# A change to a kernel

A Trainium2 kernel in raw Bass. Each change is traced through the code before it is run; then its result is given, and at the end why.

## The inputs

From the reference program:

~~~python
kernel_name = 'mk_flamingo_gated_d1_seqx_r4_4e9aef'
~~~

The reference program's inputs, by name, type and shape:

~~~text
x: float32 [8, 256, 256]
ctx_1024: float32 [8, 256, 256]
g_xattn: float32 [1]
g_ffn: float32 [1]
L0_xattn_Wq: float32 [256, 256]
L0_xattn_bq: float32 [256]
L0_xattn_Wk: float32 [256, 256]
L0_xattn_bk: float32 [256]
L0_xattn_Wv: float32 [256, 256]
L0_xattn_bv: float32 [256]
L0_xattn_Wo: float32 [256, 256]
L0_xattn_bo: float32 [256]
L0_ffn_cn_w1: float32 [256, 256]
L0_ffn_cn_b1: float32 [256]
L0_ffn_cn_w2: float32 [256, 128]
L0_ffn_cn_b2: float32 [128]
L0_ffn_cn_w3: float32 [128, 64]
L0_ffn_cn_b3: float32 [64]
L0_ffn_cn_w4: float32 [64, 1]
L0_ffn_cn_b4: float32 [1]
L0_ffn_gc_w1: float32 [256, 128]
L0_ffn_gc_b1: float32 [128]
L0_ffn_gc_w2: float32 [128, 64]
L0_ffn_gc_b2: float32 [64]
L0_ffn_gc_w3: float32 [64, 1]
L0_ffn_gc_b3: float32 [1]
L0_ffn_adaptive_range: float32 [1]
~~~

## The kernel

This version passes the check below. Parts that the changes do not touch are left out, as marked.

~~~python
import concourse.bass as bass
from concourse import mybir
from contextlib import ExitStack
FP32 = mybir.dt.float32
F32R = mybir.dt.float32r
ALU = mybir.AluOpType
ACT = mybir.ActivationFunctionType
AX = mybir.AxisListType
P = 128
B, S, D = 8, 256, 256
H = 16
DK = D // H
C = D // P
TC = S // P
HC = H // C
G = H // 4
SLOT = 32
GROUP_ROWS = 64
PARTS = 4
WARM = 18
MAX_ROWS = (GROUP_ROWS - 5, GROUP_ROWS - 1)
RING = 3
# ... lines 23 to 25 left out
PAIRS = B // 2
# ... lines 27 to 33 left out
class At:
    def __init__(self, base):
        self.base, self.u, self.ring = base, base % 2, base % RING
    def n(self):
        return self.base
    def back(self, n):
        return At(self.base - n)
    def count(self, per, more):
        return per * self.base + more
    def count_of_parity(self, per):
        return per * (self.base // 2 + 1)
    def count_stacked(self, o):
        uses = self.base // RING
        return STACKED * (uses + 1) + (16 * uses if o == 0 else 0)
class Step:
    def __init__(self, base):
        self.base = base
    def batch(self, stage):
        lag = STAGES.index(stage)
        if not 0 <= self.base - lag < B:
            return None
        return At(self.base - lag)
def run_steps(step):
    for s in range(1, LAST + 1):
        step(Step(s))
def build(nc, x, ctx_in, g_xattn, g_ffn, wq, bq, wk, bk, wv, bv, wo, bo,
          w1, b1, w2, b2, w3, b3, w4, b4, gw1, gb1, gw2, gb2, gw3, gb3, arange, out):
    with ExitStack() as stack:
        def sb(name, shape, dt=FP32):
            return stack.enter_context(nc.sbuf_tensor(name, shape, dt))
        def sem(name):
            return stack.enter_context(nc.semaphore(name))
        stacks_at = -(-nc.sbuf_base // 32) * 32
        sb("stacks", [P, 2 * RING, HC, S])
        place = lambda name, i, shape, dt: nc.alloc_sbuf_tensor_at(name, shape, dt, offset=stacks_at + i * HC * S * 4)
        q_st = [place(f"q_st{u}", 2 * u, [P, HC, S], F32R) for u in range(RING)]
        k_st = [place(f"k_st{u}", 2 * u + 1, [P, HC, S], F32R) for u in range(RING)]
        xr = place("xr", 0, [P, B, TC, D], FP32)
        mixed = place("mixed", 2, [P, PAIRS, TP, D], FP32)
        tw = place("tw", 4, [P, B, TC, D], FP32)
        uv_2 = sb("uv_2", [P, TP, 2 * D])
        ident = sb("ident", [P, P])
        ones = sb("ones", [P, P])
        zeros = sb("zeros", [2, S])
# ... lines 78 to 84 stand in the diff
        w3_sb = sb("w3_sb", [P, 64])
        w4_col = sb("w4_col", [P, 2])
        uv_hi = sb("uv_hi", [P, C, 2 * D], F32R)
        uv_lo = sb("uv_lo", [P, C, 2 * D], F32R)
# ... lines 89 to 92 left out
        bqk = sb("bqk", [P, 2, C])
        bv_col = sb("bv_col", [P, C])
        bo_bc = sb("bo_bc", [P, D])
# ... lines 96 to 102 left out
        half_b = sb("half_b", [P, 2])
        sign = sb("sign", [P, 2])
        gain = sb("gain", [P, 3])
# ... lines 106 to 112 stand in the diff
        rstd = sb("rstd", [P, TC])
        ct_hi, ct_lo = (sb(f"ct_{part}", [P, 2, C, S], F32R) for part in ("hi", "lo"))
        q_hi = sb("q_hi", [P, 2, C, S], F32R)
        q_lo = sb("q_lo", [P, 2, C, S], F32R)
        k_hi = sb("k_hi", [P, 2, C, S], F32R)
        k_lo = sb("k_lo", [P, 2, C, S], F32R)
        v_sl = sb("v_sl", [P, 2, TC, H, SLOT])
        neg_max = sb("neg_max", [P, 2, C, HC // 2, TC])
        max_parts = sb("max_parts", [P, 2, 2, C, HC // 2, TC], F32R)
        max_t = [sb(f"max_t{half}", [2 * HC * TC, P], F32R) for half in range(2)]
        probs = sb("probs", [P, 4, 4, S])
        o_t = sb("o_t", [P, 2, G, S])
        o_n = sb("o_n", [P, TC, D])
        x_b = sb("x_b", [P, TC, D])
        x2n = sb("x2n", [P, TC, D])
        ot_hi, ot_lo = (sb(f"ot_{part}", [P, C, S], F32R) for part in ("hi", "lo"))
# ... lines 129 to 131 left out
        x2 = sb("x2", [P, B, TC, D])
# ... lines 133 to 137 left out
        uv_0 = sb("uv_0", [P, TP, 2 * D])
# ... lines 139 to 147 left out
        x_parts = [[t[:, c, :, :] for c in range(C)] for t in (q_hi, q_lo, k_hi, k_lo)]
        x_hi, x_lo = x_parts[0::2], x_parts[1::2]
        tz = sb("tz", [P, UNITS, 2, TC])
        coup = sb("coup", [P, UNITS, 2, TC])
        minus_c1 = sb("minus_c1", [P, PAIRS, 2, TC])
# ... lines 153 to 160 stand in the diff
        base_c = sb("base_c", [P, B])
        bank = [stack.enter_context(nc.psum_tensor(f"bank{i}", [P, 512], FP32)) for i in range(8)]
        st_bank, s1_bank, pv_bank, misc = bank[0:2], bank[2:4], bank[4], bank[5:8]
        l1_bank, uv_bank, l2_bank, gl_bank, l3_bank, l4_bank = bank[0:2], bank[2:4], bank[4], bank[5], bank[6], bank[7]
        names = """ident_done half_neg_done params_in gates_in small_in bias_in w_tp_ready w_t_copied tanh_done
            prep_done gates_ready w4_zeroed ones_done v_zeroed v_ones aggr_done rstd_added rstd_done xn_done
            c_tp_ready ct_hi_done x_tp_ready x_t_copied
            k_ready k_hi_done k_lo_done q_ready q_hi_done q_lo_done v_ready v_done
            s1_ready s1_maxed max_hi_done max_parts_done max_tp_ready max_t_copied
            st_ready exp_done pv_done o_t_copied o_tp_ready rden_done o_normed o_nt_ready o_nt_copied
# ... lines 171 to 177 stand in the diff
        stacked = [[sem(f"stacked{u}{o}") for o in range(C)] for u in range(RING)]
        max_stored = [sem(f"max_stored{half}") for half in range(2)]
        weight_in = [sem(f"weight_in{i}") for i in range(4)]
        k_ones = [sem(f"k_ones{u}") for u in range(RING)]
        q_zeroed = [sem(f"q_zeroed{u}") for u in range(RING)]
        zeros_done = sem("zeros_done")
        stored = sem("stored")
        wq_copied = sem("wq_copied")
# ... lines 186 to 188 left out
        (ident_done, half_neg_done, params_in, gates_in, small_in, bias_in, w_tp_ready, w_t_copied, tanh_done,
         prep_done, gates_ready, w4_zeroed, ones_done, v_zeroed, v_ones, aggr_done, rstd_added, rstd_done, xn_done,
         c_tp_ready, ct_hi_done, x_tp_ready, x_t_copied,
         k_ready, k_hi_done, k_lo_done, q_ready, q_hi_done, q_lo_done, v_ready, v_done,
         s1_ready, s1_maxed, max_hi_done, max_parts_done, max_tp_ready, max_t_copied,
         st_ready, exp_done, pv_done, o_t_copied, o_tp_ready, rden_done, o_normed, o_nt_ready, o_nt_copied,
# ... lines 195 to 205 stand in the diff
            return next(m for m in range(3) if any(u[0] == use for u in USES[m]))
        def free_bank(pe, st, use):
            m = bank_of(use)
            order = USES[m]
            i = [u[0] for u in order].index(use)
            for back in range(1, 3 * len(order)):
                name, stage, signal, per, more = order[(i - back) % len(order)]
                at = Step(st.base + (i - back) // len(order)).batch(stage)
# ... lines 214 to 216 left out
            return misc[m]
        def max_bank(at, use):
            return misc[1] if use == "max0" and at.base == B - 1 else misc[bank_of(use)]
        def projected(at, use, c):
            return st_bank["qk".index(use)] if at.base == 0 and c == 1 else misc[bank_of(use)]
        def max_psum(b, j, i):
            return st_bank[i] if b.base == 0 and j % 2 else s1_bank[i]
        def uv_psum(n):
            return misc[2] if n < TP else uv_bank[n % 2]
        weight_bank = [pv_bank, misc[0], pv_bank, misc[0]]
        def flat(x):
            return x[:, :, :].rearrange("p c n -> p (c n)")
        def weight_columns(part, w):
            return part[:, w // 2, :, :].rearrange("p c n -> p (c n)")
# ... lines 231 to 233 left out
        def factor(b, i, t):
            return coef[:, b // 2, i, b % 2, t:t + 1]
        block = stack.enter_context(nc.Block())
        @block.sync
        def _(sp):
# ... lines 239 to 245 left out
            def stack_part(at, stack, i, part, o):
                sp.dma_start(stack[at.ring][i:P:PARTS, o * HC // 2:(o + 1) * HC // 2, :].bitcast(FP32),
                             part[:, at.u, o, :].bitcast(FP32)).then_inc(stacked[at.ring][o], 16)
            def stack_queries(at, blocks):
                if 0 in blocks:
                    if at.base < RING:
                        sp.wait_ge(q_zeroed[at.ring], 1)
                    else:
                        sp.wait_ge(st_ready, at.back(RING).count(16, 16))
                        sp.wait_ge(zeros_done, 1)
# ... lines 256 to 263 stand in the diff
            def stack_keys(at, blocks):
                if at.base < RING:
# ... lines 266 to 274 stand in the diff
            def store_max(at, half):
                sp.wait_ge(max_t_copied, at.count(2, half + 1))
                for i in range(2):
                    sp.dma_start(q_st[at.ring][MAX_ROWS[i]:P:GROUP_ROWS, half * (HC // 2):(half + 1) * (HC // 2), :].bitcast(FP32),
                                 max_t[half][i * HC * TC:(i + 1) * HC * TC, :].bitcast(FP32)).then_inc(max_stored[half], 16)
# ... lines 280 to 290 left out
            def load_params():
                sp.dma_start(w1_sb[:, :, :], w1.rearrange("(c p) i -> p c i", p=P)).then_inc(params_in, 16)
                sp.dma_start(w2_sb[:, :, :], w2.rearrange("(c p) i -> p c i", p=P)).then_inc(params_in, 16)
                sp.dma_start(w3_sb[:, :], w3).then_inc(params_in, 16)
                sp.dma_start(gw1_sb[:, :, :], gw1.rearrange("(c p) i -> p c i", p=P)).then_inc(params_in, 16)
# ... lines 296 to 303 stand in the diff
                if c:
                    store_max(c, 1)
                if st.base == 1:
                    stack_queries(At(1), (0,))
                    stack_keys(At(1), (0,))
                    store_max(b, 0)
                    stack_queries(At(1), (1,))
                    stack_keys(At(1), (1,))
                    load(At(3))
# ... lines 313 to 320 stand in the diff
                    load_params()
            run_steps(step)
# ... lines 323 to 331 left out
        def _(pool):
# ... lines 333 to 339 left out
            nc.gpsimd.memset(q_st[0][:, :, :].bitcast(FP32), 0.0).then_inc(q_zeroed[0], 1)
            def load_small(pairs, done):
                for dst, src in pairs:
                    pool.dma_start(dst, src, allow_slow_non_contiguous=True).then_inc(done, 16)
            def fill_second():
                nc.gpsimd.memset(q_st[1][:, :, :].bitcast(FP32), 0.0).then_inc(q_zeroed[1], 1)
                nc.gpsimd.memset(k_st[1][:, :, :].bitcast(FP32), 1.0).then_inc(k_ones[1], 1)
# ... lines 347 to 351 left out
                for ci in range(C):
                    nc.gpsimd.tensor_scalar(x2n[:, ci, 0:P], ones[:, :], bv_col[:, ci:ci + 1], None, ALU.mult).then_inc(bv_repeated, 1)
            def low_second(i, full, hi, lo, done):
                for c in range(C):
                    pool.wait_ge(full_done[i], c + 1)
                    nc.gpsimd.tensor_tensor(lo[:, 1, c, :], full[:, c, :], hi[:, 1, c, :].bitcast(FP32), ALU.subtract).then_inc(done, 1)
            def fill_third():
                nc.gpsimd.memset(q_st[2][:, :, :].bitcast(FP32), 0.0).then_inc(q_zeroed[2], 1)
                nc.gpsimd.memset(k_st[2][:, :, :].bitcast(FP32), 1.0).then_inc(k_ones[2], 1)
# ... lines 361 to 381 left out
            def scale_of(mean_var, aggr_done, sums, dst, at, added, done):
                pool.wait_ge(aggr_done, at.count(2, 2))
                nc.gpsimd.tensor_tensor(sums[:, :], mean_var[:, :, 1], eps[:, :], ALU.add).then_inc(added, 1)
# ... lines 385 to 397 left out
            def residual(d):
# ... lines 399 to 401 left out
                for t in range(TC):
                    nc.gpsimd.tensor_tensor(x_b[:, t, :], x_in[:, d.n(), t, :], bo_bc[:, :], ALU.add).then_inc(xb_done, 1)
# ... lines 404 to 459 left out
            pool.wait_ge(coefficients_done, b // 2 + 1)
            nc.gpsimd.tensor_scalar(x2[:, b, t, :], x2[:, b, t, :], factor(b, 0, t), factor(b, 1, t), ALU.mult, ALU.add
                                    ).then_inc(part_scaled, 1)
            nc.gpsimd.tensor_scalar(tw[:, b, t, :], tw[:, b, t, :], factor(b, 2, t), None, ALU.mult).then_inc(part_scaled, 1)
            pool.wait_ge(part_scaled, 2)
            nc.gpsimd.tensor_tensor(x2[:, b, t, :], x2[:, b, t, :], tw[:, b, t, :], ALU.add).then_inc(finished[b][t], 1)
        @block.tensor
        def _(pe):
            pe.wait_ge(ident_done, 2)
            def transpose_weight(i, psum):
                w = W_ORDER[i]
                pe.wait_ge(weight_in[w], 16 * C if w < 2 else 16)
                if i == 2:
# ... lines 473 to 479 stand in the diff
                                                   w_raw[:, w, co, ci * P:(ci + 1) * P], ident[:, :])
                last.then_inc(w_tp_ready, 1)
            def transposes(psum, src, ready):
                for c in range(C):
                    for t in range(TC):
                        last = nc.tensor.transpose(psum[:, c * S + t * P:c * S + (t + 1) * P],
                                                   src[:, t, c * P:(c + 1) * P], ident[:, :])
                last.then_inc(ready, 1)
            def product(psum, pairs):
                for i, (lhs_t, rhs) in enumerate(pairs):
                    last = nc.tensor.matmul(psum, lhs_t, rhs, start=(i == 0), stop=(i == len(pairs) - 1))
                return last
# ... lines 492 to 502 stand in the diff
            def project_row(psum, pairs, ready, t):
                product(psum[:, t * D:(t + 1) * D], [(src[:, t * P:(t + 1) * P], w) for src, w in pairs]).then_inc(ready, 1)
            def project_rows(psum, pairs, ready):
                for t in range(TC):
                    last = product(psum[:, t * D:(t + 1) * D], [(src[:, t * P:(t + 1) * P], w) for src, w in pairs])
                last.then_inc(ready, 1)
            def max_product(b, j, i, t):
                psum = max_psum(b, j, i)
                rows = slice(i * GROUP_ROWS, (i + 1) * GROUP_ROWS - 1)
                return nc.tensor.matmul(psum[:, t * S:(t + 1) * S],
                                        q_st[b.ring][rows, j, t * P:(t + 1) * P], k_st[b.ring][rows, j, :],
                                        start=True, stop=True)
            def exp_product(c, j, e, i):
                g, t = j // 2, j % 2
                rows = slice(e * GROUP_ROWS, (e + 1) * GROUP_ROWS)
                return nc.tensor.matmul(st_bank[e][:, i * S:(i + 1) * S],
                                        k_st[c.ring][rows, 2 * g + i, t * P:(t + 1) * P], q_st[c.ring][rows, 2 * g + i, :],
                                        start=True, stop=True)
            def max_bank_free(b, j, n):
# ... lines 522 to 525 left out
                elif j == 1:
                    pe.wait_ge(q_lo_done, 2)
# ... lines 528 to 533 left out
            def scores(b, c, j):
                if b and j % 4 == 0:
                    pe.wait_ge(stacked[b.ring][j // 4], b.count_stacked(j // 4))
# ... lines 537 to 575 left out
            def transpose_max(st, at, half, use):
                pe.wait_ge(max_parts_done, at.count(2, half + 1))
                psum = free_bank(pe, st, use)
                if use == "max0" and at.base == B - 1:
                    pe.wait_ge(v_done, B - 1)
                    psum = max_bank(at, use)
                nc.tensor.transpose(psum[0:2 * HC * TC, 0:P],
                                    max_parts[:, half, :, :, :, :].bitcast(FP32).rearrange("p a c h t -> p (a c h t)"),
                                    ident[:, :]).then_inc(max_tp_ready, 1)
            def transpose_outputs(st, d, half):
                pe.wait_ge(o_t_copied, d.count(2, half + 1))
                psum = free_bank(pe, st, "o_a" if half == 0 else "o_b")
# ... lines 588 to 592 left out
            def products(p, k):
# ... lines 594 to 596 left out
                if n == 0:
                    pe.wait_ge(w1_split, 8)
                    pe.wait_ge(max_t_copied, 2 * (B - 2) + 2)
# ... lines 600 to 612 left out
            def layer1(n):
                p = n % PAIRS
                if n < PAIRS:
                    pe.wait_ge(uv_done, TP * (p + 1))
                    src = lambda k: uv[p][k]
                else:
                    pe.wait_ge(mixed_done, n - PAIRS + 1)
                    src = lambda k: mixed[:, p, k, :]
# ... lines 621 to 637 left out
            def layer3(n):
# ... lines 639 to 641 left out
                for half in range(2):
                    last = nc.tensor.matmul(l3_bank[64 * half:64 * (half + 1), 0:S], w3_sb[:, :],
                                            h2[n % 2][:, half * S:(half + 1) * S], start=True, stop=True)
# ... lines 645 to 655 left out
            def output_bias():
                pe.wait_ge(bv_repeated, C)
                pe.wait_ge(w_lo_done, 3)
                product(misc[0][:, 0:D], [(x2n[:, ci, 0:P], part[:, ci, :].bitcast(FP32)) for part in (wo_hi, wo_lo) for ci in range(C)]
                        ).then_inc(wo_bv_ready, 1)
# ... lines 661 to 663 left out
            def transpose_x(st, a):
                pe.wait_ge(xn_done, a.count(1, 1))
                transposes(free_bank(pe, st, "x_t"), xn, x_tp_ready)
            def project_k(st, a, blocks=range(C)):
                pe.wait_ge(ct_lo_done, a.count(1, 1))
# ... lines 669 to 677 stand in the diff
                    pe.wait_ge(w_lo_done, 2)
                if b.base == B - 1:
                    pe.wait_ge(max_t_copied, b.count(2, 1))
                psum = free_bank(pe, st, "v") if t == 0 else misc[bank_of("v")]
                project_row(psum, times_kv((ct_hi[:, b.u, :, :], ct_lo[:, b.u, :, :]), 1), v_ready, t)
# ... lines 683 to 685 left out
            def project_y(st, d):
                pe.wait_ge(ot_lo_done, d.count(1, 1))
# ... lines 688 to 693 left out
            def step(st):
                a, b, c, d, e = (st.batch(x) for x in STAGES)
                a = a if st.base >= 2 else None
                for j in range(8):
# ... lines 698 to 702 left out
                    if j == 0:
                        if a:
                            transpose_context(st, a)
                        if d:
                            if d.base == 0:
                                pe.wait_ge(wo_bv_added, 1)
                            transpose_outputs(st, d, 0)
                        if c:
                            transpose_max(st, c, 1, "max1")
                    if j == 1:
                        if st.base == 1:
                            project_q(st, At(1))
                        if a:
                            transpose_x(st, a)
                        if d:
                            transpose_outputs(st, d, 1)
# ... lines 719 to 735 stand in the diff
                        transpose_state(st, e)
                    if j == 5 and st.base == 1:
                        project_v(st, b, 0)
# ... lines 739 to 751 left out
            for _ in range(WARM):
                nc.tensor.transpose(misc[1][:, 0:P], ident[:, :], ident[:, :])
            transpose_weight(0, weight_bank[0])
# ... lines 755 to 766 stand in the diff
            transpose_weight(3, weight_bank[3])
            run_steps(step)
            tail, last = Step(TAIL), At(B - 1)
# ... lines 770 to 788 left out
            transposes(misc[0], x2n, x2_tp_ready)
# ... lines 790 to 819 left out
        def _(act):
# ... lines 821 to 823 left out
            def copy_weight(i, psum):
                w = W_ORDER[i]
                act.wait_ge(w_tp_ready, i + 1)
                nc.scalar.copy(weight_columns(wkv_hi, w) if w in (1, 2) else flat(wo_hi), psum[:, :]).then_inc(w_t_copied, 1)
            def split_hi(p):
                act.wait_ge(state_ready, 2 * (2 * p + 2))
                if p < 2:
                    for last in (B - 3, B - 2, B - 1):
                        for o in range(C):
                            act.wait_ge(stacked[last % RING][o], At(last).count_stacked(o))
                else:
                    act.wait_ge(uv_ready, TP * (p - 1))
                for ci in range(C):
                    nc.scalar.copy(x_hi[p % 2][ci], state[:, 2 * p:2 * p + 2, ci, :]).then_inc(x_hi_done, 1)
            def copy_uv(p, k):
                act.wait_ge(uv_ready, TP * p + k + 1)
                nc.scalar.copy(uv[p][k], uv_psum(TP * p + k)[:, :]).then_inc(uv_done, 1)
            def project_hi(at, i, dst, ready, done, use, blocks):
                if at.base == 0 and i == 0:
                    act.wait_ge(bias_in, 16 * 6)
                for c in blocks:
                    act.wait_ge(ready, at.count(2, blocks[-1] + 1))
                    nc.scalar.activation(dst[:, at.u, c, :], projected(at, use, c)[:, c * S:(c + 1) * S], ACT.Identity,
                                         bias=bqk[:, i, c:c + 1]).then_inc(done, 1)
# ... lines 848 to 859 left out
            def gelu3(n):
# ... lines 861 to 863 left out
                nc.scalar.activation(h3[n % 2], l3_bank[:, 0:S], ACT.Gelu, bias=b3_sb[:, :]).then_inc(g3_done, 1)
            def scale_residual(i):
                b, t = SCALED_BY_ACT[i]
                act.wait_ge(coefficients_done, b // 2 + 1)
                nc.scalar.activation(x2[:, b, t, :], x2[:, b, t, :], ACT.Identity, bias=factor(b, 1, t),
                                     scale=factor(b, 0, t)).then_inc(out_scaled, 1)
# ... lines 870 to 874 left out
            def copy_context(a):
                act.wait_ge(c_tp_ready, a.count(1, 1))
# ... lines 877 to 891 stand in the diff
                                         bias=bqk[:, i, c:c + 1]).then_inc(full_done[i], 1)
            def split_k(a, blocks=range(C)):
                project_hi(a, 1, k_hi, k_ready, k_hi_done, "k", blocks)
            def copy_max(at, half, use):
                act.wait_ge(max_tp_ready, at.count(2, half + 1))
                if at.base >= 1:
                    act.wait_ge(max_stored[half], at.count(MAX_STORED, 0))
                nc.scalar.copy(max_t[half][:, :], max_bank(at, use)[0:2 * HC * TC, 0:P]).then_inc(max_t_copied, 1)
            def copy_outputs(at, half):
                act.wait_ge(pv_done, at.count(8, 4 * half + 4))
                nc.scalar.copy(o_t[:, at.u, 2 * half:2 * half + 2, :].rearrange("p g s -> p (g s)"), pv_bank[:, :]).then_inc(o_t_copied, 1)
            def copy_normed(d):
                act.wait_ge(o_nt_ready, d.count(1, 1))
                nc.scalar.copy(flat(ot_hi), misc[bank_of("o_nt")][:, :]).then_inc(o_nt_copied, 1)
            def copy_values(b):
# ... lines 907 to 909 left out
                nc.scalar.copy(v_sl[:, b.u, :, :, 0:DK], misc[bank_of("v")][:, :].rearrange("p (t h e) -> p t h e", t=TC, e=DK)
                               ).then_inc(v_done, 1)
            def copy_state(e, psum):
                act.wait_ge(x2_tp_ready, e.count(1, 1))
                for ci in range(C):
                    nc.scalar.activation(state[:, e.n(), ci, :], psum[:, ci * S:(ci + 1) * S], ACT.Identity,
                                         accum_out=sums[:, ci, e.n():e.n() + 1]).then_inc(state_ready, 1)
            def step(st):
                a, b, c, d, e = (st.batch(x) for x in STAGES)
                a = a if st.base >= 2 else None
                for j in range(8):
# ... lines 921 to 928 left out
                    if j == 0:
# ... lines 930 to 933 left out
                        if c:
                            copy_max(c, 1, "max1")
                    if j == 1:
                        if st.base == 1:
                            split_q(At(1))
                            copy_full(0, o_n, misc[bank_of("q")])
                        if a:
                            copy_x_t(a)
# ... lines 942 to 948 stand in the diff
                            copy_full(1, x_b, misc[bank_of("k")])
# ... lines 950 to 961 stand in the diff
                        if e and st.base < LAST:
                            copy_state(e, misc[bank_of("x2_t")])
# ... lines 964 to 980 left out
                    act.wait_ge(gates_in, 16 * 6)
                    nc.scalar.activation(tanh_g[:, :], scal[:, 0:2], ACT.Tanh).then_inc(tanh_done, 1)
# ... lines 983 to 993 stand in the diff
            copy_weight(3, weight_bank[3])
            run_steps(step)
# ... lines 996 to 999 left out
            copy_state(At(B - 2), misc[bank_of("x2_t")])
# ... lines 1001 to 1011 left out
            copy_state(last, misc[0])
# ... lines 1013 to 1015 left out
            nc.scalar.activation(gh1[:, :], gl_bank[:, 0:B], ACT.Gelu, bias=gb1_sb[:, :], scale=1.0 / S).then_inc(gl_done, 1)
# ... lines 1017 to 1047 left out
        def _(dve):
            nc.vector.memset(ones[:, :], 1.0).then_inc(ones_done, 1)
            nc.vector.memset(k_st[0][:, :, :].bitcast(FP32), 1.0).then_inc(k_ones[0], 1)
            def low_part(dst, psum, hi, hi_done, count, done):
                dve.wait_ge(hi_done, count)
                nc.vector.tensor_tensor(dst, psum, hi.bitcast(FP32), ALU.subtract).then_inc(done, 1)
            def weight_lo(i):
                w = W_ORDER[i]
                low_part(weight_columns(wkv_lo, w), weight_bank[i][:, :], weight_columns(wkv_hi, w), w_t_copied, i // 2 + 1, w_lo_done)
            def output_weight_lo():
                low_part(flat(wo_lo), weight_bank[3][:, :], flat(wo_hi), w_t_copied, 3, w_lo_done)
            def split_normed(d):
# ... lines 1060 to 1066 stand in the diff
                nc.vector.tensor_tensor(bo_bc[:, :], bo_bc[:, :], misc[0][:, 0:D], ALU.add).then_inc(wo_bv_added, 1)
                dve.wait_ge(tanh_done, 1)
                dve.wait_ge(wo_bv_added, 1)
                nc.vector.tensor_scalar(bo_bc[:, :], bo_bc[:, :], tanh_g[:, 0:1], None, ALU.mult).then_inc(gates_ready, 1)
            def prepare_signs():
# ... lines 1072 to 1074 left out
                nc.vector.memset(sign[64:P, 1:2], 1.0).then_inc(signs_done, 1)
            def prepare_ffn():
                dve.wait_ge(small_in, 16 * 10)
                nc.vector.tensor_scalar(gw3_rep[:, :], ones[0:64, :], gw3_col[:, :], None, ALU.mult)
                nc.vector.tensor_scalar(half_b[:, :], scal[:, 3:5], 0.5, None, ALU.mult)
                nc.vector.tensor_scalar(gain[:, 0:1], scal[:, 2:3], 0.3, None, ALU.mult)
                nc.vector.tensor_scalar(gain[:, 1:2], scal[:, 2:3], 0.7, None, ALU.mult).then_inc(prep_done, 1)
            def split_w1(j):
                if j == 0:
                    dve.wait_ge(params_in, 16 * 5)
                    dve.wait_ge(signs_done, 1)
                moved, ci = divmod(j % 4, C)
                cols = slice(moved * D, (moved + 1) * D)
                factor = (sign[:, 1 - ci:2 - ci] if moved else ones[:, 0:1])
                w1_rows = w1_sb[:, 1 - ci if moved else ci, :]
                if j < 4:
                    nc.vector.tensor_scalar(uv_hi[:, ci, cols], w1_rows, factor, None, ALU.mult).then_inc(w1_split, 1)
                else:
                    dve.wait_ge(w1_split, 4)
                    nc.vector.scalar_tensor_tensor(uv_lo[:, ci, cols], w1_rows, factor,
                                                   uv_hi[:, ci, cols].bitcast(FP32), ALU.mult, ALU.subtract
                                                   ).then_inc(w1_split, 1)
# ... lines 1097 to 1102 left out
            def split_max(at, half):
# ... lines 1104 to 1106 left out
                hi, lo = (max_parts[:, half, i, :, :, :].rearrange("p c h t -> p c (h t)") for i in range(2))
# ... lines 1108 to 1110 left out
                nc.vector.tensor_tensor(lo, nm, hi.bitcast(FP32), ALU.subtract).then_inc(max_parts_done, 1)
# ... lines 1112 to 1120 left out
            def residual_sum(d):
                dve.wait_ge(y_ready, d.count(1, 1))
                dve.wait_ge(xb_done, d.count(2, 2))
                nc.vector.scalar_tensor_tensor(x2[:, d.n(), :, :].rearrange("p t d -> p (t d)"),
                                               misc[0][:, :], tanh_g[:, 0:1], x_b[:, :, :].rearrange("p t d -> p (t d)"),
                                               ALU.mult, ALU.add).then_inc(x2_done, 1)
# ... lines 1127 to 1133 left out
            def project_lo(at, i, hi, lo, hi_done, done, use, blocks):
                for c in blocks:
                    dve.wait_ge(hi_done, at.count(2, blocks[-1] + 1))
                    nc.vector.scalar_tensor_tensor(lo[:, at.u, c, :], projected(at, use, c)[:, c * S:(c + 1) * S], bqk[:, i, c:c + 1],
                                                   hi[:, at.u, c, :].bitcast(FP32), ALU.add, ALU.subtract).then_inc(done, 1)
            def norm_outputs(d, half):
                dve.wait_ge(o_tp_ready, d.count(2, half + 1))
                src = misc[bank_of("o_a")][:, :].rearrange("p (t h e) -> p t h e", t=TC, e=SLOT)
                rd = rden[:, :, :, :].rearrange("p t g i -> p t (g i)")
                nc.vector.reciprocal(rd, src[:, :, :, DK]).then_inc(rden_done, 1)
# ... lines 1144 to 1146 left out
                nc.vector.tensor_tensor(o_n[:, :, half * P:(half + 1) * P].rearrange("p t (h e) -> p t h e", e=DK),
                                        src[:, :, :, 0:DK], rd.unsqueeze(3).to_broadcast([P, TC, HC, DK]),
                                        ALU.mult).then_inc(o_normed, 1)
            def split_lo(p):
                for ci in range(C):
                    dve.wait_ge(x_hi_done, 2 * p + ci + 1)
                    nc.vector.tensor_tensor(x_lo[p % 2][ci], state[:, 2 * p:2 * p + 2, ci, :],
                                            x_hi[p % 2][ci].bitcast(FP32), ALU.subtract).then_inc(x_parts_done, 1)
# ... lines 1155 to 1164 left out
            def low_q(a, blocks=range(C)):
                project_lo(a, 0, q_hi, q_lo, q_hi_done, q_lo_done, "q", blocks)
            def low_k(a, blocks=range(C)):
                project_lo(a, 1, k_hi, k_lo, k_hi_done, k_lo_done, "k", blocks)
            def step(st):
                a, b, c, d, e = (st.batch(x) for x in STAGES)
                a = a if st.base >= 2 else None
                for j in range(8):
# ... lines 1173 to 1185 left out
                        split_context(a)
                    if j == 2:
                        if d:
# ... lines 1189 to 1201 stand in the diff
                        output_statistics(d)
                    if st.base == 2 and j == 7:
                        prepare_signs()
# ... lines 1205 to 1217 left out
            input_statistics(At(0))
            normalize_input(At(0))
# ... lines 1220 to 1231 stand in the diff
            norm_outputs(last, 1)
            split_normed(last)
            residual_sum(last)
# ... lines 1235 to 1237 left out
            for t in range(TC):
                ins = nc.vector.tensor_scalar(x2n[:, t, :], x2[:, B - 1, t, :], mean_all[:, B - 1, t:t + 1],
                                              rstd_all[:, B - 1, t:t + 1], ALU.subtract, ALU.mult)
            ins.then_inc(x2n_done, 1)
            split_lo(PAIRS - 1)
            dve.wait_ge(gl_done, 3)
            nc.vector.tensor_scalar(base_c[:, :], gz[:, :], gain[:, 1:2], 0.1, ALU.mult, ALU.add).then_inc(base_done, 1)
            dve.wait_ge(base_done, 1)
            def tt(dst, x, y, op):
                return nc.vector.tensor_tensor(dst, x, y, op)
            def scale_tiles(tiles):
                for b, t in tiles:
                    nc.vector.tensor_scalar(x2[:, b, t, :], x2[:, b, t, :], factor(b, 0, t), factor(b, 1, t), ALU.mult, ALU.add)
                dve.drain()
            def finish_tiles(tiles):
                for b, t in tiles:
                    if (b, t) in SCALED_BY_ACT:
                        dve.wait_ge(out_scaled, SCALED_BY_ACT.index((b, t)) + 1)
                    nc.vector.scalar_tensor_tensor(x2[:, b, t, :], tw[:, b, t, :], factor(b, 2, t),
                                                   x2[:, b, t, :], ALU.mult, ALU.add).then_inc(finished[b][t], 1)
# ... lines 1258 to 1276 left out
            for n in range(UNITS):
# ... lines 1278 to 1283 left out
                if cycle < CYCLES - 1:
                    for k in range(TP):
                        last = nc.vector.scalar_tensor_tensor(mixed[:, p, k, :], v_of(p, k), column(c, k),
                                                              u_of(p, k) if cycle == 0 else mixed[:, p, k, :], ALU.mult, ALU.add)
                    last.then_inc(mixed_done, 1)
                if cycle == 0:
                    nc.vector.tensor_scalar(minus_c1[:, p, :, :], c1, -1.0, None, ALU.mult)
                    dve.drain()
                    turn_v(p)
                if cycle == 1:
                    m = mean_all[:, 2 * p:2 * p + 2, :]
                    tt(prod[:, p, :, :], c, c1, ALU.mult)
                    tt(beta2[:, p, :, :], c, c1, ALU.add)
                    dve.drain()
                    nc.vector.tensor_scalar(alpha2[:, p, :, :], prod[:, p, :, :], -1.0, 1.0, ALU.mult, ALU.add)
                    nc.vector.tensor_scalar(coef_0[:, p, 2, :, :], beta2[:, p, :, :], tanh_g[:, 1:2], None, ALU.mult)
                    dve.drain()
                    nc.vector.tensor_scalar(coef_1[:, p, 2, :, :], alpha2[:, p, :, :], tanh_g[:, 1:2], None, ALU.mult)
                    nc.vector.scalar_tensor_tensor(coef_1[:, p, 0, :, :], coef_0[:, p, 2, :, :], -1.0, r, ALU.mult, ALU.mult)
                    dve.drain()
                    tt(gr_alpha2[:, p, :, :], coef_1[:, p, 2, :, :], r, ALU.mult)
                    nc.vector.scalar_tensor_tensor(coef_1[:, p, 1, :, :], coef_1[:, p, 0, :, :], -1.0, m, ALU.mult, ALU.mult)
                    dve.drain()
# ... lines 1307 to 1315 stand in the diff
        'L0_xattn_Wv', 'L0_xattn_bv', 'L0_xattn_Wo', 'L0_xattn_bo',
        'L0_ffn_cn_w1', 'L0_ffn_cn_b1', 'L0_ffn_cn_w2', 'L0_ffn_cn_b2', 'L0_ffn_cn_w3', 'L0_ffn_cn_b3',
        'L0_ffn_cn_w4', 'L0_ffn_cn_b4', 'L0_ffn_gc_w1', 'L0_ffn_gc_b1', 'L0_ffn_gc_w2', 'L0_ffn_gc_b2',
        'L0_ffn_gc_w3', 'L0_ffn_gc_b3', 'L0_ffn_adaptive_range']
def kernel(**inputs):
# ... lines 1321 to 1330 left out
    args.append(nc.dram_tensor("out_0_dram", (B, S, D), _mybir.dt.float32, kind="ExternalOutput").ap())
# ... lines 1332 to 1334 left out
~~~

## The check

Each version is built for the chip and then run in the instruction-level simulator with its race detector on. The run must end, and the outputs must be finite and agree with the reference within bounds. A version can fail by a data race, a semaphore race, a deadlock, NaN or inf, wrong values, a read of memory that it has not written, or a refusal by the build. The simulator fills memory that was never written with NaN and refuses most reads of bytes that still belong to an earlier tile.

## Change 1, to the kernel above

~~~diff
--- before.py
+++ after.py
@@ -78,7 +78,7 @@
         half_neg = sb("half_neg", [P, TC])
         eps = sb("eps", [P, TC])
         wkv_hi, wkv_lo = (sb(f"wkv_{part}", [P, 2, C, D], F32R) for part in ("hi", "lo"))
-        wq_t = sb("wq_t", [P, C, D])
+        wq_hi, wq_lo = (sb(f"wq_{part}", [P, C, D], F32R) for part in ("hi", "lo"))
         wo_hi, wo_lo = (sb(f"wo_{part}", [P, C, D], F32R) for part in ("hi", "lo"))
         w1_sb = sb("w1_sb", [P, C, D])
         w2_sb = sb("w2_sb", [P, C, P])
@@ -106,7 +106,7 @@
         x_in = sb("x_in", [P, B, TC, D])
         c_in = sb("c_in", [P, 2, TC, D])
         xn = sb("xn", [P, TC, D])
-        x_t = sb("x_t", [P, C, S])
+        xt_hi, xt_lo = (sb(f"xt_{part}", [P, C, S], F32R) for part in ("hi", "lo"))
         stats = sb("stats", [P, TC, 6])
         mean_var = sb("mean_var", [P, TC, 2])
         var_eps = sb("var_eps", [P, TC])
@@ -153,8 +153,8 @@
         alpha2 = sb("alpha2", [P, PAIRS, 2, TC])
         beta2 = sb("beta2", [P, PAIRS, 2, TC])
         prod = sb("prod", [P, PAIRS, 2, TC])
-        gr_alpha2 = sb("gr_alpha2", [P, PAIRS, 2, TC])
-        coef_0, coef_1, coef_c, coef = (sb(f"coef_{i}", [P, PAIRS, 3, 2, TC]) for i in ("0", "1", "c", "sum"))
+        gr_alpha2 = prod
+        coef_0, coef_1, coef = (sb(f"coef_{i}", [P, PAIRS, 3, 2, TC]) for i in ("0", "1", "sum"))
         gh1 = sb("gh1", [P, B])
         gh2 = sb("gh2", [64, B])
         gz = sb("gz", [P, B])
@@ -171,7 +171,7 @@
             xb_done y_ready x2_done aggr2_done rstd2_added rstd2_done x2n_done x2_tp_ready state_ready
             l1_ready g1_done l2_ready g2_done l3_ready g3_done l4_ready tanh_z_done coup_done
             x_hi_done x_parts_done uv_ready uv_done mixed_done xr_done tw_done gl_ready gl_done base_done signs_done
-            w_lo_done ct_lo_done bv_repeated wo_bv_ready wo_bv_added out_scaled coefficients_done w1_split ot_lo_done""".split()
+            w_lo_done ct_lo_done bv_repeated wo_bv_ready wo_bv_added out_scaled coefficients_done w1_split ot_lo_done xt_lo_done""".split()
         sem_of = {n: sem(n) for n in names}
         x_loaded = [sem(f"x_loaded{n}") for n in range(B)]
         c_loaded = [sem(f"c_loaded{u}") for u in range(2)]
@@ -195,11 +195,11 @@
          xb_done, y_ready, x2_done, aggr2_done, rstd2_added, rstd2_done, x2n_done, x2_tp_ready,
          state_ready, l1_ready, g1_done, l2_ready, g2_done, l3_ready, g3_done, l4_ready, tanh_z_done, coup_done,
          x_hi_done, x_parts_done, uv_ready, uv_done, mixed_done, xr_done, tw_done, gl_ready, gl_done, base_done,
-          signs_done, w_lo_done, ct_lo_done, bv_repeated, wo_bv_ready, wo_bv_added, out_scaled, coefficients_done, w1_split, ot_lo_done) = [sem_of[n] for n in names]
+          signs_done, w_lo_done, ct_lo_done, bv_repeated, wo_bv_ready, wo_bv_added, out_scaled, coefficients_done, w1_split, ot_lo_done, xt_lo_done) = [sem_of[n] for n in names]
         USES = [
             [("o_a", "D", o_normed, 2, 1), ("o_b", "D", o_normed, 2, 2), ("o_nt", "D", ot_lo_done, 1, 1), ("y", "D", x2_done, 1, 1)],
             [("c_t", "A", ct_lo_done, 1, 1), ("k", "A", k_lo_done, 2, 2), ("v", "B", v_done, 1, 1)],
-            [("max1", "C", max_t_copied, 2, 2), ("x_t", "A", x_t_copied, 1, 1), ("q", "A", q_lo_done, 2, 2),
+            [("max1", "C", max_t_copied, 2, 2), ("x_t", "A", xt_lo_done, 1, 1), ("q", "A", q_lo_done, 2, 2),
              ("max0", "B", max_t_copied, 2, 1), ("x2_t", "E", state_ready, 2, 2)],
         ]
         def bank_of(use):
@@ -256,8 +256,9 @@
                         sp.dma_start(q_st[at.ring][MAX_ROWS[0]:P:GROUP_ROWS, :, :].bitcast(FP32), zeros[:, :].unsqueeze(1).to_broadcast([2, HC, S])).then_inc(stacked[at.ring][0], 16)
                 sp.wait_ge(q_hi_done, at.count(2, 1 + blocks[-1]))
                 for o in blocks:
-                    stack_part(at, q_st, 0, q_hi, o)
-                    stack_part(at, q_st, 2, q_hi, o)
+                    if at.base > 0 or o > 0:
+                        stack_part(at, q_st, 0, q_hi, o)
+                        stack_part(at, q_st, 2, q_hi, o)
                 sp.wait_ge(q_lo_done, at.count(2, 1 + blocks[-1]))
                 for o in blocks:
                     stack_part(at, q_st, 1, q_lo, o)
@@ -266,9 +267,8 @@
                     sp.wait_ge(k_ones[at.ring], 1)
                 sp.wait_ge(k_hi_done, at.count(2, 1 + blocks[-1]))
                 for o in blocks:
-                    if at.base > 0 or o > 0:
-                        stack_part(at, k_st, 0, k_hi, o)
-                        stack_part(at, k_st, 1, k_hi, o)
+                    stack_part(at, k_st, 0, k_hi, o)
+                    stack_part(at, k_st, 1, k_hi, o)
                 sp.wait_ge(k_lo_done, at.count(2, 1 + blocks[-1]))
                 for o in blocks:
                     stack_part(at, k_st, 2, k_lo, o)
@@ -296,8 +296,8 @@
                 sp.dma_start(gw2_sb[:, :], gw2).then_inc(params_in, 16)
             load(At(2))
             for o in range(C):
+                stack_keys(At(0), (o,))
                 stack_queries(At(0), (o,))
-                stack_keys(At(0), (o,))
             def step(st):
                 a, b, c = st.batch("A"), st.batch("B"), st.batch("C")
                 a = a if st.base >= 2 else None
@@ -313,8 +313,8 @@
                 if a:
                     if a.base + 2 < B:
                         load(At(a.base + 2))
+                    stack_keys(a, range(C))
                     stack_queries(a, range(C))
-                    stack_keys(a, range(C))
                 if b and st.base > 1:
                     store_max(b, 0)
                 if st.base == 2:
@@ -473,7 +473,7 @@
                     pe.wait_ge(w_t_copied, 1)
                     pe.wait_ge(w_lo_done, 1)
                 if i == 3:
-                    pe.wait_ge(wq_copied, 1)
+                    pe.wait_ge(wq_copied, 2)
                 for ci in range(C):
                     for co in range(C):
                         last = nc.tensor.transpose(psum[:, ci * D + co * P:ci * D + (co + 1) * P],
@@ -492,11 +492,13 @@
             def times_kv(src, w):
                 return [(s_part[:, ci, :], w_part[:, w, ci, :]) for s_part, w_part in
                         ((src[0], wkv_hi), (src[0], wkv_lo), (src[1], wkv_hi)) for ci in range(C)]
+            def times_parts(src, hi, lo):
+                return [(s_part[:, ci, :], w_part[:, ci, :]) for s_part, w_part in
+                        ((src[0], hi), (src[0], lo), (src[1], hi)) for ci in range(C)]
             def times_q(src):
-                return [(src[:, ci, :], wq_t[:, ci, :]) for ci in range(C)]
+                return times_parts(src, wq_hi, wq_lo)
             def times_o(src):
-                return [(s_part[:, ci, :], w_part[:, ci, :]) for s_part, w_part in
-                        ((src[0], wo_hi), (src[0], wo_lo), (src[1], wo_hi)) for ci in range(C)]
+                return times_parts(src, wo_hi, wo_lo)
             def project(psum, pairs, ready, blocks):
                 for co in blocks:
                     product(psum[:, co * S:(co + 1) * S], [(w[:, co * P:(co + 1) * P], src) for src, w in pairs]).then_inc(ready, 1)
@@ -669,9 +671,9 @@
                 psum = free_bank(pe, st, "k") if blocks[0] == 0 else projected(a, "k", 1)
                 project(psum, times_kv((ct_hi[:, a.u, :, :], ct_lo[:, a.u, :, :]), 0), k_ready, blocks)
             def project_q(st, a, blocks=range(C)):
-                pe.wait_ge(x_t_copied, a.count(1, 1))
+                pe.wait_ge(xt_lo_done, a.count(1, 1))
                 psum = free_bank(pe, st, "q") if blocks[0] == 0 else projected(a, "q", 1)
-                project(psum, times_q(x_t), q_ready, blocks)
+                project(psum, times_q((xt_hi, xt_lo)), q_ready, blocks)
             def project_v(st, b, t):
                 if b.base == 0:
                     pe.wait_ge(w_t_copied, 2)
@@ -719,17 +721,16 @@
                         if st.base == LAST:
                             transpose_state(st, e)
                     if j == 2 and a:
-                        project_q(st, a)
+                        project_k(st, a)
                     if j == 3:
                         if st.base == 1:
                             project_k(st, At(1))
                         if d:
                             transpose_normed(st, d)
                         if a:
-                            project_k(st, a)
-                    if j == 4:
-                        if b:
-                            transpose_max(st, b, 0, "max0")
+                            project_q(st, a)
+                    if b and j == (4 if st.base == 1 else 5):
+                        transpose_max(st, b, 0, "max0")
                     if j == 5 and d:
                         project_y(st, d)
                     if j == 6 and e and st.base < LAST:
@@ -755,12 +756,12 @@
             transpose_weight(1, weight_bank[1])
             transpose_context(Step(0), At(0))
             transpose_x(Step(0), At(0))
-            pe.wait_ge(wq_copied, 1)
+            pe.wait_ge(wq_copied, 2)
             pe.wait_ge(w_t_copied, 1)
             pe.wait_ge(w_lo_done, 1)
             for o in range(C):
+                project_k(Step(0), At(0), (o,))
                 project_q(Step(0), At(0), (o,))
-                project_k(Step(0), At(0), (o,))
             transpose_weight(2, weight_bank[2])
             transpose_context(Step(1), At(1))
             transpose_x(Step(1), At(1))
@@ -877,15 +878,15 @@
                 nc.scalar.copy(ct_hi[:, a.u, :, :].rearrange("p c s -> p (c s)"), misc[bank_of("c_t")][:, :]).then_inc(ct_hi_done, 1)
             def copy_x_t(a):
                 act.wait_ge(x_tp_ready, a.count(1, 1))
-                nc.scalar.copy(x_t[:, :, :].rearrange("p c s -> p (c s)"), misc[bank_of("x_t")][:, :]).then_inc(x_t_copied, 1)
+                nc.scalar.copy(flat(xt_hi), misc[bank_of("x_t")][:, :]).then_inc(x_t_copied, 1)
             def split_q(a, blocks=range(C)):
                 project_hi(a, 0, q_hi, q_ready, q_hi_done, "q", blocks)
-            def stack_first_keys():
-                act.wait_ge(k_ones[0], 1)
-                act.wait_ge(k_hi_done, 1)
-                for i in range(2):
-                    act.dma_start(k_st[0][i:P:PARTS, 0:HC // 2, :].bitcast(FP32),
-                                  k_hi[:, 0, 0, :].bitcast(FP32)).then_inc(stacked[0][0], 16)
+            def stack_first_queries():
+                act.wait_ge(q_zeroed[0], 1)
+                act.wait_ge(q_hi_done, 1)
+                for i in (0, 2):
+                    act.dma_start(q_st[0][i:P:PARTS, 0:HC // 2, :].bitcast(FP32),
+                                  q_hi[:, 0, 0, :].bitcast(FP32)).then_inc(stacked[0][0], 16)
             def copy_full(i, dst, psum):
                 for c in range(C):
                     nc.scalar.activation(dst[:, c, :], psum[:, c * S:(c + 1) * S], ACT.Identity,
@@ -942,7 +943,7 @@
                         if st.base == LAST:
                             copy_state(e, misc[bank_of("x2_t")])
                     if j == 2 and a:
-                        split_q(a)
+                        split_k(a)
                     if j == 3:
                         if st.base == 1:
                             split_k(At(1))
@@ -950,12 +951,12 @@
                         if d:
                             copy_normed(d)
                         if a:
-                            split_k(a)
+                            split_q(a)
                     if j == 4:
                         if c:
                             copy_outputs(c, 0)
-                        if b:
-                            copy_max(b, 0, "max0")
+                    if b and j == (4 if st.base == 1 else 5):
+                        copy_max(b, 0, "max0")
                     if j == 6 and st.base == 1:
                         copy_values(b)
                     if j == 7:
@@ -983,11 +984,11 @@
             copy_weight(0, weight_bank[0])
             copy_context(At(0))
             copy_x_t(At(0))
+            split_k(At(0), (0,))
             split_q(At(0), (0,))
-            split_k(At(0), (0,))
-            stack_first_keys()
+            stack_first_queries()
+            split_k(At(0), (1,))
             split_q(At(0), (1,))
-            split_k(At(0), (1,))
             copy_weight(2, weight_bank[2])
             copy_context(At(1))
             copy_x_t(At(1))
@@ -1060,7 +1061,11 @@
                 low_part(flat(ot_lo), misc[bank_of("o_nt")][:, :], flat(ot_hi), o_nt_copied, d.count(1, 1), ot_lo_done)
             def copy_query_weight():
                 dve.wait_ge(w_tp_ready, 2)
-                nc.vector.tensor_copy(flat(wq_t), weight_bank[1][:, :]).then_inc(wq_copied, 1)
+                nc.vector.tensor_copy(flat(wq_hi), weight_bank[1][:, :]).then_inc(wq_copied, 1)
+            def query_weight_lo():
+                low_part(flat(wq_lo), weight_bank[1][:, :], flat(wq_hi), wq_copied, 1, wq_copied)
+            def split_input(a):
+                low_part(flat(xt_lo), misc[bank_of("x_t")][:, :], flat(xt_hi), x_t_copied, a.count(1, 1), xt_lo_done)
             def prepare_gates():
                 dve.wait_ge(wo_bv_ready, 1)
                 dve.wait_ge(gates_in, 16 * 6)
@@ -1189,13 +1194,15 @@
                             norm_outputs(d, 1)
                         if 1 < st.base and st.base + 1 < B:
                             input_statistics(At(st.base + 1))
+                    if j == 2 and a:
+                        split_input(a)
                     if j == 3 and a:
-                        low_q(a)
+                        low_k(a)
                     if j == 4:
                         if d:
                             split_normed(d)
                         if a:
-                            low_k(a)
+                            low_q(a)
                     if j == 6 and d:
                         residual_sum(d)
                     if j == 7 and d:
@@ -1220,12 +1227,15 @@
             weight_lo(0)
             copy_query_weight()
             split_context(At(0))
+            query_weight_lo()
+            split_input(At(0))
             input_statistics(At(1))
             for o in range(C):
+                low_k(At(0), (o,))
                 low_q(At(0), (o,))
-                low_k(At(0), (o,))
             weight_lo(2)
             split_context(At(1))
+            split_input(At(1))
             run_steps(step)
             last = At(B - 1)
             norm_outputs(last, 0)
@@ -1307,9 +1317,9 @@
                     nc.vector.tensor_scalar(coef_0[:, p, 0, :, :], gr_alpha2[:, p, :, :], 1.0, None, ALU.add)
                     nc.vector.scalar_tensor_tensor(coef_0[:, p, 1, :, :], gr_alpha2[:, p, :, :], -1.0, m, ALU.mult, ALU.mult)
                 if cycle == 2:
-                    tt(coef_c[:, p, :, :, :], coef_1[:, p, :, :, :], c.unsqueeze(1).to_broadcast([P, 3, 2, TC]), ALU.mult)
+                    tt(coef[:, p, :, :, :], coef_1[:, p, :, :, :], c.unsqueeze(1).to_broadcast([P, 3, 2, TC]), ALU.mult)
                     dve.drain()
-                    tt(coef[:, p, :, :, :], coef_0[:, p, :, :, :], coef_c[:, p, :, :, :], ALU.add).then_inc(coefficients_done, 1)
+                    tt(coef[:, p, :, :, :], coef_0[:, p, :, :, :], coef[:, p, :, :, :], ALU.add).then_inc(coefficients_done, 1)
                     dve.drain()
                     finish(p)
 _INS = ['x', 'ctx_1024', 'g_xattn', 'g_ffn', 'L0_xattn_Wq', 'L0_xattn_bq', 'L0_xattn_Wk', 'L0_xattn_bk',
~~~

### Trace

**Step 1. Hunks in order.**
- `wq_t` becomes `wq_hi`, `wq_lo`; `x_t` becomes `xt_hi`, `xt_lo`, all F32R.
- `gr_alpha2` aliases `prod`; `coef_c` is dropped.
- `xt_lo_done` is added to both name lists; in `USES`, misc[2]'s "x_t" is now freed by it.
- SP: the hi parts of q for batch 0, block 0 are skipped instead of those of k; keys are stacked before queries in the prologue and in the steps from 2 on.
- PE: `wq_copied` waits go to 2; products go through `times_parts`; k at j=2, q at j=3, "max0" at j=5 except in step 1.
- ACT: `stack_first_queries`, k before q, `copy_max` half 0 at j=5.
- DVE: `query_weight_lo`, `split_input`, k before q, coefficients in place.

**Step 2. Space.** `wq_lo` and `xt_lo` add C*256*4 = 2048 bytes each per partition. `coef_c` gives back 4*3*2*2*4 = 192 and `gr_alpha2` 64. Growth is 3840 bytes. Several declarations are left out, so the total cannot be formed; saving 256 bytes hints at a tight fit. This stays a residual risk.

**Step 3. Names.** The two lists end in `..., w1_split, ot_lo_done, xt_lo_done` alike. One more semaphore is used; the full count is not printed.

**Step 4. Query weight.** DVE: `tensor_copy(flat(wq_hi), ...)` raises `wq_copied` to 1, then `low_part(..., wq_copied, 1, wq_copied)` waits for 1 and raises it to 2. That wait covers the same-engine read after write. PE waits for 2 before reading either part and before `transpose_weight(3)` overwrites misc[0]. Only DVE increments it in the printed lines, in sequence, so neither wait can be met by a wrong increment. One input is in PSUM and one in SBUF, which is legal.

**Step 5. Prologue chain.** PE runs weights 0 and 1, context 0, x 0, then waits. DVE runs `weight_lo(0)`, the query copy, `split_context(At(0))`, `query_weight_lo`, `split_input(At(0))`. The last needs `x_t_copied` 1, which ACT gives after `copy_x_t(At(0))`. Then PE does k0, q0, k1, q1; ACT and DVE follow the same order. Block 0 lies in misc[1] and misc[2]; block 1 in st_bank[1] for k and st_bank[0] for q. The four banks differ, so no collision arises.

**Step 6. Does `split_input(At(1))` before `run_steps` deadlock?** It needs `x_t_copied` 2, hence `transpose_x(Step(1), At(1))`, hence `xn_done` 2. DVE has already run `input_statistics(At(1))`. The engine that normalizes batch 1 is in left-out lines. If that were DVE inside its step, a cycle would form; the explicit DVE `normalize_input(At(0))`, beside the scale work on Pool, does not settle it. No printed line shows a cycle.

**Step 7. First stack DMAs.** For batch 0, block 0, ACT issues q rows i = 0 and 2 after `q_zeroed[0]` and `q_hi_done` 1, adding 32 to `stacked[0][0]`. SP skips exactly those and now issues both k hi parts after `k_ones[0]`. Each side keeps two DMAs, so `count_stacked` is still met only by the full sum. The q lo part uses row 1, disjoint from 0 and 2.

**Step 8. Has k lost its guard on ring reuse?** `stack_queries` holds `sp.wait_ge(st_ready, at.back(RING).count(16, 16))`; `stack_keys` waits only for `k_hi_done` and `k_lo_done` once base is 3 or more. Keys now go first, so for batch 3 the DMA into k_st[0] is no longer behind `st_ready` 16. The other chain: SP waits `k_hi_done` 8; ACT's activation waited `k_ready` 8; PE issued that product at step 3, j=2. Batch 0 was stage C in step 2, where `exp_product(c, ...)` last reads k_st[0], and its max products ran in step 1. The Trainium skill's TensorE page states that matmuls start and complete in program order, so `k_ready` 8 means those reads are over. Batch 7 over batch 4 is the same: step 7 against stage C in step 6. The order holds by another path.

**Step 9. Are the counts on `stacked` safe with keys early?** Batch 3 adds to `stacked[0]` only after step 3's k product, while PE passed its batch 0 waits in step 1. The zero-row DMA still adds 16 in block 0 and stays before `store_max` for that batch. PE's wait for batch 3 asks for the whole total, all of it owed by batches 0 and 3.

**Step 10. q_hi and k_hi reuse.** The product of batch 2 follows PE's waits on `stacked[0][0]` and `[0][1]` in step 1, so ACT overwrites parity 0 after the DMAs read it. Moving k up to j=2 leaves it a step later.

**Step 11. Bank order, misc[2], step 4.** PE: max1 j=0, x_t j=1, q j=3, max0 j=5, x2_t j=6. `USES` lists that order. q waits `xt_lo_done` 5, given by DVE at j=2; max0 waits `q_lo_done` 10, given by `low_q` at j=4. Had max0 stayed at j=4 it would have stalled on that. misc[1]: c_t j=0, k j=2, v later.

**Step 12. Cycles inside a step.** PE j=2 needs `ct_lo_done` (DVE earlier); ACT j=2 `split_k`; DVE j=3 `low_k`. PE j=3 needs DVE j=2 `split_input`, which needs ACT j=1. ACT j=3 `split_q`, DVE j=4 `low_q`, PE j=5 max0, ACT j=5 copy. Every edge points forward.

**Step 13. Last batch.** `project_v` for B-1 waits `max_t_copied` 15, so max0 must come first on PE. The unprinted calls of `project_v` stand after the j=5 lines within an iteration; max0 is placed before them. `v_done` 7 comes from earlier batches. Step 1 keeps j=4, ahead of its `project_v` at j=5.

**Step 14. x parts reuse.** ACT overwrites `xt_hi` for batch 2 after `x_tp_ready` 3, later on PE than the batch 1 product. DVE overwrites `xt_lo` after `x_t_copied` 3. The same program-order statement closes both.

**Step 15. j==1 wait on `q_lo_done` 2.** It guards st_bank[0]; st_bank[1] needs `k_lo_done` 2. DVE now does low k1 before low q1, so reaching `q_lo_done` 2 comes later than k's, which only strengthens this.

**Step 16. Coefficients.** `prod` is read for `alpha2`, a drain follows, and two drains later `gr_alpha2` overwrites it. `coef` is written, drained, then summed over itself at equal addresses; readers on ACT and Pool wait `coefficients_done`, and DVE drains before `finish(p)`. Hi/lo products keep three of four terms, dropping only lo times lo, so values should stay near the reference.

**Step 17. Weighing.** No certain fault was found. The riskiest access is the key DMA into k_st for base 3 and up, closed by `sp.wait_ge(k_hi_done, ...)` through `k_ready` and PE order. Left over are the unseen normalization of batch 1 and the space total. The forecast is a pass.

Verdict before the run: it passes the check (chance of passing: 80 in 100).

### Result

The version failed with a data race.

~~~text
RaceCondition: Single-core race (core 0)
READ(bqk) without proper synchronization with prior op WRITE(bqk) that updates bias_in to 48, but this READ only waited on bias_in >= 0. The prior op is SDMA packets on HWDGE queue of SP (qSPDynamicHW) engines 0,1,2,3,4,5,6,7,8,9,10,11,12,13,14,15 (#4 on engine 0).
Prior Instruction I-65 :  SP DMACopy out=[dt.float32@bqk_set+2:[[4, 128], [1, 1], [1, 1]]] in=[dt.float32@in_L0_xattn_bk_dram_set:[[1, 32], [32, 4], [1, 1]]] queue=qSPDynamicHW mode=Copy oob_is_err=True cce_op=AluOpType.bypass single_packet=False ant_dge_precooked=False  update:S[bias_in]+=16
Current Instruction I-2982 : ACT Activation wait:S[k_ready]>=1 out=[dt.float32r@k_hi_set:[[1024, 128], [1, 256]]] in=[dt.float32@bank6_set:[[512, 128], [1, 256]], dt.float32@bqk_set+2:[[4, 128], [1, 1]], 1, 0] func=ActivationFunctionType.Identity  update:S[k_hi_done]++1
~~~

## Trying a fix

The current instruction is the ACT activation that waits `k_ready` >= 1 and writes `k_hi` for batch 0, block 0, with its bias in `bqk` at +2, the k column. The prior one is SP's DMA of bk into that column, which brings `bias_in` to 48; the read has waited on `bias_in` >= 0. `project_hi` waits for `16 * 6` only under `if at.base == 0 and i == 0:`, the q call. The change puts `split_k(At(0), (0,))` before `split_q(At(0), (0,))`, so i = 1 runs first and skips the wait. The wait has to precede the first bias read on ACT. Keying it to i = 1 keeps the new order and covers the q calls behind it. DVE's `low_k` and `low_q` read `bqk` after `k_hi_done` and `q_hi_done`, so the same wait covers them.

~~~diff
--- before.py
+++ after.py
@@ -841,5 +841,5 @@
                 nc.scalar.copy(uv[p][k], uv_psum(TP * p + k)[:, :]).then_inc(uv_done, 1)
             def project_hi(at, i, dst, ready, done, use, blocks):
-                if at.base == 0 and i == 0:
+                if at.base == 0 and i == 1:
                     act.wait_ge(bias_in, 16 * 6)
                 for c in blocks:
~~~

ACT now waits for all six bias DMAs before its first k activation, and every later bias read on ACT and DVE follows that wait. No count, semaphore or byte is added, and the wait moves only one call earlier, so a new deadlock is unlikely. What remains is a second fault hidden by the first: the key stacks now ahead of SP's `st_ready` wait, or left-out guards that relied on q coming before k. Chance of passing: 82 in 100.

The patched version passed the check.

The run confirms that with the test on i = 1 the race on `bqk` is gone and that no second fault shows under the check; the patched version was not run on a chip. The patch cures the fault: the wait again comes before ACT's first bias read. It gives up no part of the change; ACT's first k activation now waits for all six bias DMAs. The lines that issue those DMAs are left out: the number six is taken from the existing wait for `16 * 6`, and the message shows only the DMA of bk that brings `bias_in` to 48. The printed lines show no other place to mend.

## Why change 1 failed

What decides the case is that a wait protects only the reads that come after it on its engine, or that are ordered behind it through a semaphore. Before the change the query call came first on ACT, so its wait stood ahead of the key call as well, although the key call has none of its own.

The rule for the load comes from the message and from the Trainium skill's page "DMA: Bandwidth & Descriptors": only the full completion count shows that the data has landed. Nothing printed orders the bias DMAs before the first key activation, so a chip could read stale bias too (not run).

The trace in hindsight. Step 5 went wrong. It noted that "ACT and DVE follow the same order" and tested only whether the four PSUM banks differ. It never asked what else `project_hi` reads. The swap of the two calls was visible, and the printed helper holds a conditional wait beside an operand, `bqk[:, i, c:c + 1]`, used for both values of i. Step 12 checked cross-engine edges within a step, but not waits hidden in a helper that depend on which call comes first.

Step 17 inherited the miss of step 5: it named the key DMA as the riskiest access, while the unguarded read was that of `bqk`. The deadlock that step 6 weighed did not appear when the patched version ran, and the space total that step 2 left open did not stop the build.

To carry over. When a change swaps two calls of a shared helper, evaluate the helper's conditional waits for whichever call now runs first, and check every operand it reads, scalar biases included, against those waits.
